# A change to a kernel

A Trainium2 kernel in raw Bass. Each change is traced through the code before it is run; then its result is given, and at the end why.

## The inputs

The reference program's inputs, by name, type and shape:

~~~text
L0_attn_a_x: float32 [16, 256, 128]
L0_attn_a_Wq: float32 [128, 128]
L0_attn_a_bq: float32 [128]
L0_attn_a_Wk: float32 [128, 128]
L0_attn_a_bk: float32 [128]
L0_attn_a_Wv: float32 [128, 128]
L0_attn_a_bv: float32 [128]
L0_attn_a_Wp: float32 [128, 128]
L0_attn_a_bp: float32 [128]
L0_attn_b_Wq: float32 [128, 128]
L0_attn_b_bq: float32 [128]
L0_attn_b_Wk: float32 [128, 128]
L0_attn_b_bk: float32 [128]
L0_attn_b_Wv: float32 [128, 128]
L0_attn_b_bv: float32 [128]
L0_attn_b_Wo: float32 [128, 128]
L0_attn_b_bo: float32 [128]
L0_attn_b_rel_emb: float32 [257, 8]
L0_ffn_gate_weight: float32 [8, 128]
L0_ffn_w1: float32 [8, 512, 128]
L0_ffn_b1: float32 [8, 512]
L0_ffn_w2: float32 [8, 128, 512]
L0_ffn_b2: float32 [8, 128]
~~~

## The kernel

This version passes the check below. Parts that the changes do not touch are left out, as marked.

~~~python
from contextlib import ExitStack
import concourse.bass as bass
from concourse import mybir
F32 = mybir.dt.float32
F16 = mybir.dt.float16
I32 = mybir.dt.int32
ALU = mybir.AluOpType
ACT = mybir.ActivationFunctionType
AX = mybir.AxisListType
P = 128
B, T, D = 16, 256, 128
NT = B * T
TILES = NT // P
HEADS, DH = 16, 8
G = 4
SLOTS = HEADS // G
KH = T // P
NB = 2
PAIRS = B // NB
GT = NB * T
QH = T // 2
QCOLS = NB * HEADS * QH
EXPERTS, HID = 8, 512
HC = HID // P
BLOCKS = NT // 512
GATED = 4 * 128 * 6
EPS = 1e-5
REL = 2 * T - 1
REL_MAX = 128
MROW = 24
MSCALE = 256.0
SCALE = float(DH) ** -0.5
ONE = 2
BLK = 10
# ... lines 35 to 45 left out
        self.ready = sem("ready")
# ... lines 47 to 68 left out
        self.qm = sem("qm")
# ... lines 70 to 88 left out
        self.at = sem("at")
# ... lines 90 to 93 left out
    def __init__(self, sem):
        self.cnt = sem("cnt")
        self.tot = sem("tot")
        self.step = sem("step")
        self.gate = sem("gate")
# ... lines 99 to 107 left out
        self.mm1 = sem("mm1")
        self.high = sem("high")
        self.gelu = sem("gelu")
        self.gated = sem("gated")
        self.b2_used = sem("b2_used")
        self.mm2 = sem("mm2")
        self.low = sem("low")
        self.begun = [self.gelu, self.gated, self.b2_used, self.mm2, self.low]
def network(nc, x, wa, wb, bias_a, bias_b, bv_a, bv_b, bp_a, bp_b, rel, masks, ident, gate, w1, b1, w2, b2, out):
    with ExitStack() as ctx:
        def sb(name, shape, dt):
            return ctx.enter_context(nc.sbuf_tensor(name, shape, dt))
# ... lines 120 to 143 left out
        share = sb("share", [P, 16384], F16)
        w1h, w1l, w2h, w2l = (share[:, 4096 * n:4096 * n + 4096] for n in range(4))
        qm = [share[:, 8192 * n:8192 * n + 8192] for n in range(2)]
# ... lines 147 to 185 left out
        ps = ctx.enter_context(nc.psum_tensor("ps", [P, 8, 512], F32))
        def region(u):
            return ps[:, 2 + u % 3, :]
        def sem(phase):
            return lambda name: ctx.enter_context(nc.semaphore(f"{phase}_{name}"))
        su = Setup(sem("setup"))
        LN = [LayerNorm(sem(f"ln{n}")) for n in range(4)]
        AT = [Attention(sem(f"attn{n}")) for n in "ab"]
        TH = [Threshold(sem(f"thr{n}")) for n in range(2)]
        FF = [Experts(sem(f"ffn{n}")) for n in range(2)]
        out_done = ctx.enter_context(nc.semaphore("out_done"))
        block = ctx.enter_context(nc.Block())
        def heads(cols, b, slot):
            return cols.rearrange("p (g b s q) -> p g b s q", g=G, b=NB, s=SLOTS)[:, :, b, slot, :]
        def since(eng, sem, n):
            if not isinstance(n, int) or n > 0:
                eng.wait_ge(sem, n)
        @block.sync
        def _(sp):
            for n in range(4):
                sp.dma_start(xs[:, 1024 * n:1024 * n + 1024], x[:, 1024 * n:1024 * n + 1024]).then_inc(su.x, 16)
            for dst, src in ((ident32, ident), (mask, masks), (qkb[0], bias_a), (qkb[1], bias_b), (bv[0], bv_a),
                             (bv[1], bv_b), (bp[0], bp_a), (bp[1], bp_b), (gt32, gate), (b1s, b1), (b2s, b2)):
                sp.dma_start(dst[:], src).then_inc(su.consts, 16)
            for dst, src in ((rawa, wa), (rawb, wb), (rawr, rel)):
                sp.dma_start(dst, src).then_inc(su.weights, 16)
            for s in FF:
                for sem in s.begun:
                    sp.sem_inc(sem, ONE)
            for a in range(2):
                s = AT[a]
                if a == 0:
                    for dst, src in ((raw1, w1), (raw2, w2)):
                        sp.dma_start(dst, src).then_inc(FF[0].raw, 16)
                with sp.Fori(0, PAIRS // 2) as i:
                    for k in range(4):
                        sp.wait_ge(s.m3h, 4 * i + k + 1)
                        dst = qm[k // 2][MROW:MROW + 1, k % 2 * QCOLS:(k % 2 + 1) * QCOLS]
                        sp.dma_start(dst.rearrange("p (k q) -> p k q", q=32), m3h[:]).then_inc(s.m_row, 16)
                if a == 1:
                    sp.wait_ge(s.s2, 32 * PAIRS)
                    for dst, src in ((raw1, w1), (raw2, w2)):
                        sp.dma_start(dst, src).then_inc(FF[1].raw, 16)
            sp.wait_ge(FF[1].gated, ONE + BLOCKS * EXPERTS)
            for n in range(4):
                sp.dma_start(out[:, 1024 * n:1024 * n + 1024], xs[:, 1024 * n:1024 * n + 1024]).then_inc(out_done, 16)
            sp.wait_ge(out_done, 64)
        QUERIES = range(4)
        KEYS_VALUES = range(4, 10)
        def beside(p, qh, projections, rel_on):
            t, pn = 2 * p + qh + 1, p + 1 + qh
            return [("relative", k, t) for k in range(16)] * rel_on + [("first", k, t) for k in range(16)] \
                + [("project", k, pn) for k in projections[:2]] + [("maxima", 0, t)] \
                + [("project", k, pn) for k in projections[2:]]
        def before(rel_on):
            return [("project", k, 0) for k in range(10)] + beside(0, -1, [], rel_on) + [("project", k, 1) for k in QUERIES]
        def portion(v, part, items, projections):
            early, late = len(projections[:2]), len(projections[2:])
            n = len(items) - early - late - 1
            if v < 6:
                c = 2 * v + part
                return range(n * c // 12, n * (c + 1) // 12 + (early + 1 if c == 11 else 0))
            n += early + 1
            return range(n + late * (v - 6) // 2, n + late * (v - 5) // 2) if part else []
        def bank(n):
            return ps[:, (0, 1, 5)[n % 3], :]
        def opening(work, count, first, rest):
            first(0)
            first(1)
            for n in (0, 1):
                rest(n)
                first(n + 2)
            for n in range(10):
                work(n)
            for n in range(2, 8):
                rest(n)
                if n < 6:
                    first(n + 2)
            for n in range(10, count):
                work(n)
        def closing(v, first, rest, lag):
            if v >= lag and v - lag < 7:
                first(v - lag)
            if v >= lag + 2:
                rest(v - lag - 2)
        def pe_setup(pe):
            pe.wait_ge(su.consts, 176)
            pe.wait_ge(su.weights, 48)
            for k in range(2 * BLK):
                raw = rawa if k < BLK else rawb
                if k == 0:
                    pe.wait_ge(su.binar, 1)
                if k >= 2:
                    pe.wait_ge(su.evac, k - 1)
                kk = k % BLK
                nc.tensor.transpose(ps[:, k % 2, 0:P], raw[:, kk * P:kk * P + P], ident32[:]).then_inc(su.tr, 1)
        def pe_ln(pe, s, after):
            banks = (0, 1) if after else (6, 7)
            def transposes(n):
                j = n % 2
                pe.wait_ge(s.normed, n + 1)
                pe.wait_ge(s.normed2, n + 1)
                since(pe, s.low, n - 1)
                for t in range(4):
                    m = nc.tensor.transpose(ps[:, banks[j], t * P:t * P + P], xn[after][:, j, t * P:t * P + P],
                                            ident32[:])
                m.then_inc(s.tr, 1)
            def logits(n):
                if not after:
                    return
                pe.wait_ge(s.low, n + 1)
                for t in range(4):
                    k = n * 4 + t
                    o = ps[:, 5, k * EXPERTS:(k + 1) * EXPERTS]
                    nc.tensor.matmul(o, xh[:, k * P:k * P + P], gth[:], start=True, stop=False)
                    nc.tensor.matmul(o, xh[:, k * P:k * P + P], gtl[:], start=False, stop=False)
                    m = nc.tensor.matmul(o, xl[:, k * P:k * P + P], gth[:], start=False, stop=True)
                m.then_inc(s.logit, 1)
            return transposes, logits
        def pe_attn(pe, a):
# ... lines 306 to 318 left out
            def prep(o, k, p):
                if k < 8:
# ... lines 321 to 323 left out
                    nc.tensor.matmul(o, wth[a][:, w], xl[:, tok], start=False, stop=False)
                    nc.tensor.matmul(o, wtl[a][:, w], xh[:, tok], start=False, stop=True).then_inc(s.proj, 1)
                else:
                    for j in range(2):
# ... lines 328 to 364 left out
            def max_transpose(o, t):
                pe.wait_ge(s.r2, t + 1)
                nc.tensor.transpose(o[:, 0:P], r2[:], ident32[:]).then_inc(s.rt, 1)
            def work(items, n, p, par, qh):
                if n >= 3:
                    left(*items[n - 3])
                kind, k, x = items[n]
                if kind == "project":
                    prep(bank(n), k, x)
                elif kind == "relative":
                    relative(bank(n), k, p, par, qh)
                elif kind == "first":
                    first_pass(bank(n), k, p, par, qh)
                else:
                    max_transpose(bank(n), x)
            def second_pass(v, t, par, qh):
# ... lines 381 to 385 left out
                for kh in range(KH):
# ... lines 387 to 389 left out
                    elif u >= 3:
                        pe.wait_ge(s.exp, 16 * t + u - 2)
                    scores(region(u), b, slot, kh, par, qh, True).then_inc(s.s2, 1)
            def pv(v, t, p, par):
                b, slot = v // 4, v % 4
# ... lines 395 to 412 left out
            def back_transpose(n):
                pe.wait_ge(s.a, n + 1)
                nc.tensor.transpose(ps[:, 7, 0:P], asb[:], ident32[:]).then_inc(s.at, 1)
            def project(n):
                pe.wait_ge(s.at_copy, n + 1)
                nc.tensor.matmul(ps[:, 7, 0:P], ats[:], wpt[a][:], start=True, stop=True).then_inc(s.pp, 1)
            def step(p, par, qh, projections, first=False, last=False):
                t = 2 * p + qh
                pn, parn, qn = (p, par, 1) if qh == 0 else (p + 1, 1 - par, 0)
                items = beside(p, qh, projections, rel_on)
                for v in range(8):
                    second_pass(v, t, par, qh)
                    if v == 0 and not last:
                        if qh == 0:
                            pe.wait_ge(s.evac, 8 * PAIRS if isinstance(p, int) and p == PAIRS - 1 else 8 * p + 12)
                        else:
                            pe.wait_ge(s.v_out, 4 * (p + 2))
                    for part in range(2):
                        if part == 0 and not first:
                            if v == 0:
                                pv(7, t - 1, p if qh else p - 1, par if qh else 1 - par)
                            if v == 1:
                                out_transpose(2 * t - 1)
                            if v == 2:
                                back_transpose(2 * t - 1)
                            if v == 3:
                                project(2 * t - 1)
                        if part == 0 and v == 5:
                            out_transpose(2 * t)
                        if part == 1 and v:
                            pv(v - 1, t, p, par)
                        if part == 1 and v == 6:
                            back_transpose(2 * t)
                        if part == 1 and v == 7:
                            project(2 * t)
                        for n in portion(v, part, items, projections) if not last else []:
                            work(items, n, pn, parn, qn)
                    if last:
                        closing(v, *next_ln, 1)
            items = before(rel_on)
            def begin(n):
                if n == 0:
                    pe.wait_ge(LN[2 * a].low, 1)
                if items[n] == ("project", 0, 1):
                    pe.wait_ge(LN[2 * a].low, 8)
                work(items, n, 0, 0, 0)
            next_ln = pe_ln(pe, LN[2 * a + 1], 1)
            opening(begin, len(items), *pe_ln(pe, LN[2 * a], 0))
            step(0, 0, 0, KEYS_VALUES, first=True)
            with pe.Fori(0, PAIRS // 2 - 1) as i:
                for par in range(2):
                    step(2 * i + par, par, 1, QUERIES)
                    step(2 * i + par + 1, 1 - par, 0, KEYS_VALUES)
            step(PAIRS - 2, 0, 1, [])
# ... lines 467 to 478 left out
        def pe_threshold(pe, s):
            pe.wait_ge(s.cnt, 1)
            nc.tensor.matmul(ps[:, 6, 0:1], ones16[:], cnt[:, 0:1], start=True, stop=True).then_inc(s.tot, 1)
            with pe.Fori(0, 15) as i:
                pe.wait_ge(s.cnt, 3 * i + 4)
                nc.tensor.matmul(ps[:, 6, 0:3], ones16[:], cnt[:], start=True, stop=True).then_inc(s.tot, 1)
            pe.wait_ge(s.cnt, 47)
            nc.tensor.matmul(ps[:, 6, 0:1], ones16[:], cnt[:, 0:1], start=True, stop=True).then_inc(s.tot, 1)
        def pe_ffn(pe, s, ln):
            def up(i, e):
                for c in range(HC):
                    n = HC * (EXPERTS * i + e) + c
                    since(pe, s.gelu, ONE + n - HC + 1)
                    w = slice(e * HID + c * P, e * HID + c * P + P)
                    tok = bass.ds(i * 512, 512)
                    nc.tensor.matmul(ps[:, c, :], w1h[:, w], xh[:, tok], start=True, stop=False)
                    nc.tensor.matmul(ps[:, c, :], w1h[:, w], xl[:, tok], start=False, stop=False)
                    nc.tensor.matmul(ps[:, c, :], w1l[:, w], xh[:, tok], start=False, stop=True).then_inc(s.mm1, 1)
            def down(i, e):
                n = EXPERTS * i + e
                hi, lo = ((hh, hl), (hh2, hl2))[e % 2]
                pe.wait_ge(s.low, ONE + HC * (n + 1))
                pe.wait_ge(s.high, HC * (n + 1))
                pe.wait_ge(s.gated, ONE + n - 1)
                for t in range(4):
                    for c in range(HC):
                        h = slice(c * 512 + t * P, c * 512 + t * P + P)
                        w = slice((e * HC + c) * P, (e * HC + c + 1) * P)
                        o = ps[:, 4 + e % 2, t * P:t * P + P]
                        nc.tensor.matmul(o, hi[:, h], w2h[:, w], start=c == 0, stop=False)
                        nc.tensor.matmul(o, hi[:, h], w2l[:, w], start=False, stop=False)
                        m = nc.tensor.matmul(o, lo[:, h], w2h[:, w], start=False, stop=c == HC - 1)
                m.then_inc(s.mm2, 1)
            def tokens(i, last):
                for e in range(1, EXPERTS + 1 - last):
                    up(i + e // EXPERTS, e % EXPERTS)
                    if e == 2:
                        pe.wait_ge(s.gst, i + 1)
                        pe.wait_ge(s.b2_used, ONE + i)
                        for t in range(4):
                            m = nc.tensor.transpose(ps[0:EXPERTS, 6, t * P:t * P + P],
                                                    gst[:, t * EXPERTS:(t + 1) * EXPERTS], ident32[:])
                        m.then_inc(s.gT, 1)
                    if e == 3:
                        pe.wait_ge(s.gTs, i + 1)
                        for t in range(4):
                            m = nc.tensor.matmul(ps[:, 7, t * P:t * P + P], gtt[:, t * P:t * P + P], b2s[:],
                                                 start=True, stop=True)
                        m.then_inc(s.b2, 1)
                    down(i, e - 1)
            pe.wait_ge(ln.low, 8)
            pe.wait_ge(ln.logit_out, 1)
            pe.wait_ge(s.w_high, 2)
            pe.wait_ge(s.w_low, 2)
            up(0, 0)
            with pe.Fori(0, BLOCKS - 1) as i:
                tokens(i, False)
            tokens(BLOCKS - 1, True)
            down(BLOCKS - 1, EXPERTS - 1)
        @block.tensor
        def _(pe):
            pe_setup(pe)
            pe.wait_ge(su.evac, 2 * BLK)
            pe.wait_ge(su.split, 1)
            pe_attn(pe, 0)
            pe_threshold(pe, TH[0])
            pe_ffn(pe, FF[0], LN[1])
            pe_attn(pe, 1)
            pe_threshold(pe, TH[1])
            pe_ffn(pe, FF[1], LN[3])
        def act_columns(act, s, k, tiles):
            act.wait_ge(s.col, k + 1)
            nc.scalar.activation(lnv[:, 3, tiles], lnv[:, 2, tiles], ACT.Sqrt).then_inc(s.sqrt, 1)
            act.wait_ge(s.cols, k + 1)
        def act_ln(act, s, after):
            banks = (0, 1) if after else (6, 7)
            def normalise(n):
                since(act, s.tr, n - 1)
                for t in range(2, 4):
                    k = n * 4 + t
                    m = nc.scalar.activation(xn[after][:, n % 2, t * P:t * P + P], xs[:, k * P:k * P + P], ACT.Identity,
                                             bias=lnv[:, 3, k:k + 1], scale=lnv[:, 7, k:k + 1])
                m.then_inc(s.normed2, 1)
            def high(n):
                act.wait_ge(s.tr, n + 1)
                nc.scalar.activation(xh[:, n * 512:n * 512 + 512], ps[:, banks[n % 2], :], ACT.Copy).then_inc(s.high, 1)
            return normalise, high
        def act_attn(act, a):
            s = AT[a]
            rel_on = a == 1
            def evacuate(o, k, p):
                act.wait_ge(s.proj, 8 * p + k + 1)
                since(act, s.split, 8 * p + k - 3)
                nc.scalar.activation(x32[:, k % 4, :], o, ACT.Identity, bias=qkb[a][:, k:k + 1])\
                  .then_inc(s.evac, 1)
            def relative_high(o, u, t, qh):
# ... lines 575 to 581 left out
                nc.scalar.activation(dst, src, ACT.Copy).then_inc(s.e_high, 1)
            def work(items, n, qh):
                kind, k, x = items[n]
                if kind == "project" and k < 8:
                    evacuate(bank(n), k, x)
                elif kind == "relative":
                    relative_high(bank(n), k, x, qh)
# ... lines 589 to 595 left out
            def out_copy(n):
                act.wait_ge(s.pv, 4 * (n + 1))
                since(act, s.ot, n)
                nc.scalar.activation(osb[:], ps[:, 6, :], ACT.Copy).then_inc(s.o_copy, 1)
            def back_copy(n):
                act.wait_ge(s.at, n + 1)
                nc.scalar.activation(ats[:], ps[:, 7, 0:P], ACT.Copy).then_inc(s.at_copy, 1)
            def step(p, par, qh, projections, first=False, last=False):
                t = 2 * p + qh
                items = beside(p, qh, projections, rel_on)
                for v in range(8):
                    exponential(v, t)
                    if not first:
                        if v == 0:
                            out_copy(2 * t - 1)
                        if v == 2:
                            back_copy(2 * t - 1)
                    for part in range(2):
                        if part == 1 and v == 4:
                            out_copy(2 * t)
                        if part == 1 and v == 6:
                            back_copy(2 * t)
                        for n in portion(v, part, items, projections) if not last else []:
                            work(items, n, 1 - qh)
                    if last:
                        if v == 0:
                            act_columns(act, LN[2 * a + 1], 0, slice(0, TILES - 4))
                        closing(v, *next_ln, 0)
            items = before(rel_on)
            next_ln = act_ln(act, LN[2 * a + 1], 1)
            act_columns(act, LN[2 * a], 0, slice(0, TILES))
            opening(lambda n: work(items, n, 0), len(items), *act_ln(act, LN[2 * a], 0))
            step(0, 0, 0, KEYS_VALUES, first=True)
            with act.Fori(0, PAIRS // 2 - 1) as i:
                for par in range(2):
                    step(2 * i + par, par, 1, QUERIES)
                    step(2 * i + par + 1, 1 - par, 0, KEYS_VALUES)
            step(PAIRS - 2, 0, 1, [])
            step(PAIRS - 1, 1, 0, [])
            step(PAIRS - 1, 1, 1, [], last=True)
            out_copy(4 * PAIRS - 1)
            back_copy(4 * PAIRS - 1)
            next_ln[1](6)
            act_columns(act, LN[2 * a + 1], 1, slice(TILES - 4, TILES))
            for stage in next_ln:
                stage(7)
        def act_ffn(act, s):
            def gelu(i, e):
                for c in range(HC):
                    n = HC * (EXPERTS * i + e) + c
                    act.wait_ge(s.mm1, n + 1)
                    since(act, s.low, ONE + n - HC + 1)
                    nc.scalar.activation(h32[:, c * 512:c * 512 + 512], ps[:, c, :], ACT.Gelu_apprx_tanh,
                                         bias=b1s[:, e * HC + c:e * HC + c + 1]).then_inc(s.gelu, 1)
            gelu(0, 0)
            with act.Fori(0, BLOCKS - 1) as i:
                for e in range(1, EXPERTS + 1):
                    gelu(i + e // EXPERTS, e % EXPERTS)
            for e in range(1, EXPERTS):
                gelu(BLOCKS - 1, e)
        @block.scalar
        def _(act):
            act.wait_ge(su.weights, 48)
            act.wait_ge(su.ones, 5)
            nc.scalar.activation(sg, rawa, ACT.Sign).then_inc(su.sign, 1)
            for a in range(2):
                act_attn(act, a)
                act.wait_ge(FF[a].raw, 32)
                act.wait_ge(AT[a].s2, 32 * PAIRS)
                nc.scalar.activation(w1h, raw1, ACT.Copy).then_inc(FF[a].w_high, 1)
                nc.scalar.activation(w2h, raw2, ACT.Copy).then_inc(FF[a].w_high, 1)
                act_ffn(act, FF[a])
        def dve_setup(v):
            nc.vector.memset(vp[0][:], 0.0).then_inc(su.ones, 1)
            nc.vector.memset(vp[1][:], 0.0).then_inc(su.ones, 1)
            nc.vector.memset(ones16[:], 1.0).then_inc(su.ones, 1)
            v.wait_ge(su.ones, 3)
            for n in range(2):
                nc.vector.memset(vp[n][:].rearrange("p (n c) -> p n c", c=32)[:, :, 8:9], 1.0).then_inc(su.ones, 1)
            v.wait_ge(su.x, 64)
            with v.Fori(0, 4) as i:
                for k in range(8):
                    statistics(8 * i + k, LN[0])
            v.wait_ge(su.weights, 48)
            v.wait_ge(su.consts, 176)
            nc.vector.tensor_copy(ident16[:], ident32[:]).then_inc(su.alpha, 1)
            nc.vector.tensor_reduce(alpha[:], rawa.rearrange("p (n c) -> p n c", c=P), AX.X, ALU.add,
                                    apply_absolute_value=True).then_inc(su.alpha, 1)
            v.wait_ge(su.alpha, 2)
            nc.vector.tensor_scalar(alpha[:], alpha[:], 1.0 / D, None, ALU.mult).then_inc(su.alpha, 1)
            v.wait_ge(su.sign, 1)
            v.wait_ge(su.alpha, 3)
            nc.vector.tensor_tensor(sg, sg, rawa, ALU.subtract).then_inc(su.alpha, 1)
            v.wait_ge(su.alpha, 4)
            nc.vector.tensor_tensor(rawa, rawa, sg, ALU.add).then_inc(su.alpha, 1)
            v.wait_ge(su.alpha, 5)
            blocks = rawa.rearrange("p (n c) -> p n c", c=P)
            nc.vector.tensor_tensor(blocks, blocks, alpha[:].unsqueeze(2).broadcast_to([P, BLK, P]), ALU.mult)\
              .then_inc(su.binar, 1)
            for k in range(2 * BLK):
                a, kk = k // BLK, k % BLK
                v.wait_ge(su.tr, k + 1)
                src = ps[:, k % 2, 0:P]
                if kk < 9:
                    w = slice(kk * P, kk * P + P)
                    nc.vector.tensor_copy(wth[a][:, w], src).then_inc(su.alpha, 1)
                    v.wait_ge(su.alpha, 6 + 9 * a + kk)
                    nc.vector.tensor_tensor(wtl[a][:, w], src, wth[a][:, w], ALU.subtract).then_inc(su.evac, 1)
                else:
                    nc.vector.tensor_copy(wpt[a][:], src).then_inc(su.evac, 1)
            n = 5 + 18
            for hi, lo, raw in ((gth, gtl, gt32[:]),):
                nc.vector.tensor_copy(hi[:], raw).then_inc(su.alpha, 1)
                n += 1
                v.wait_ge(su.alpha, n)
                nc.vector.tensor_tensor(lo[:], raw, hi[:], ALU.subtract).then_inc(su.alpha, 1)
                n += 1
            nc.vector.tensor_copy(tmp16[:, 0:REL], rawr).then_inc(su.alpha, 1)
            n += 1
            v.wait_ge(su.alpha, n)
            nc.vector.scalar_tensor_tensor(out=relh[:], in0=tmp16[:, 0:REL], scalar=mask[:, 1:2], in1=rawr,
                                           op0=ALU.mult, op1=ALU.add).then_inc(su.split, 1)
        def statistics(k, s):
            nc.vector.bn_stats(stats[:, bass.ds(k, 1), :].rearrange("p a b -> p (a b)"), xs[:, bass.ds(k * P, P)])\
              .then_inc(s.stats, 1)
        def dve_columns(v, s, k, tiles):
            v.wait_ge(s.stats, tiles.stop)
            n = [11 * k]
            def link(m):
                n[0] += 1
                m.then_inc(s.rstd, 1)
                v.wait_ge(s.rstd, n[0])
            me, ve, mo, vo = (stats[:, tiles, j] for j in (1, 2, 4, 5))
            c = [lnv[:, j, tiles] for j in range(8)]
            link(nc.vector.tensor_tensor(c[0], me, mo, ALU.add))
            link(nc.vector.tensor_tensor(c[1], me, mo, ALU.subtract))
            link(nc.vector.tensor_tensor(c[4], ve, vo, ALU.add))
            link(nc.vector.tensor_scalar(c[0], c[0], 0.5, None, ALU.mult))
            link(nc.vector.tensor_tensor(c[1], c[1], c[1], ALU.mult))
            link(nc.vector.tensor_scalar(c[4], c[4], 1.0 / D, EPS, ALU.mult, ALU.add))
            nc.vector.scalar_tensor_tensor(out=c[2], in0=c[1], scalar=0.25, in1=c[4], op0=ALU.mult, op1=ALU.add)\
              .then_inc(s.col, 1)
            v.wait_ge(s.sqrt, k + 1)
            link(nc.vector.reciprocal(c[5], c[3]))
            v.wait_ge(s.col, k + 1)
            link(nc.vector.tensor_tensor(c[6], c[5], c[5], ALU.mult))
            link(nc.vector.tensor_tensor(c[6], c[6], c[2], ALU.mult))
            link(nc.vector.tensor_scalar(c[6], c[6], -0.5, 1.5, ALU.mult, ALU.add))
            link(nc.vector.tensor_tensor(c[7], c[6], c[5], ALU.mult))
            nc.vector.scalar_tensor_tensor(out=c[3], in0=c[0], scalar=-1.0, in1=c[7], op0=ALU.mult, op1=ALU.mult)\
              .then_inc(s.cols, 1)
        def dve_ln(v, s, after):
            banks = (0, 1) if after else (6, 7)
            def normalise(n):
                since(v, s.tr, n - 1)
                for t in range(2):
                    k = n * 4 + t
                    m = nc.vector.tensor_scalar(xn[after][:, n % 2, t * P:t * P + P], xs[:, k * P:k * P + P],
                                                lnv[:, 0, k:k + 1], lnv[:, 7, k:k + 1], ALU.subtract, ALU.mult)
                m.then_inc(s.normed, 1)
            def low(n):
                v.wait_ge(s.high, n + 1)
                nc.vector.tensor_tensor(xl[:, n * 512:n * 512 + 512], ps[:, banks[n % 2], :],
                                        xh[:, n * 512:n * 512 + 512], ALU.subtract).then_inc(s.low, 1)
            return normalise, low
        def dve_attn(v, a):
# ... lines 762 to 793 left out
            def reduce(o, w, t):
# ... lines 795 to 797 left out
                nc.vector.tensor_reduce(dst, o.rearrange("p (g q k) -> p g q k", g=G, k=32), AX.X, ALU.max,
                                        apply_transpose=True).then_inc(s.s1_used, 1)
                if w == 15:
                    v.wait_ge(s.s1_used, 16 * (t + 1))
                    nc.vector.tensor_tensor(r2[:], rmax[:, 0, :], rmax[:, 1, :], ALU.max).then_inc(s.r2, 1)
            def maxima(o, t):
                v.wait_ge(s.rt, t + 1)
                nc.vector.tensor_reduce(m3[:], o[:, 0:P].rearrange("p (k q) -> p q k", k=4), AX.X, ALU.max)\
                  .then_inc(s.m3, 1)
                v.wait_ge(s.m3, t + 1)
                nc.vector.tensor_scalar(m3h[:], m3[:], -1.0 / MSCALE, None, ALU.mult).then_inc(s.m3h, 1)
            def work(items, n, par, qh):
                kind, k, x = items[n]
                if kind == "project":
                    prep(bank(n), k, x, par)
                elif kind == "relative":
                    relative_low(bank(n), k, x, qh)
                elif kind == "first":
                    reduce(bank(n), k, x)
                else:
                    maxima(bank(n), x)
# ... lines 819 to 825 left out
            def residual(n, tile):
                v.wait_ge(s.pp, n + 1)
                xc = xs[:, bass.ds(tile * P, P)]
                nc.vector.tensor_tensor(xc, xc, ps[:, 7, 0:P], ALU.add).then_inc(s.x_new, 1)
            def after(n, tile):
                v.wait_ge(s.x_new, n + 1)
                statistics(tile, LN[2 * a + 1])
            def step(p, par, qh, projections, first=False, last=False):
                t = 2 * p + qh
                items = beside(p, qh, projections, rel_on)
                for c in range(8):
                    if not first:
                        if c == 1:
                            normalise(2 * t - 1)
                        if c == 3:
                            residual(2 * t - 1, 4 * (p if qh else p - 1) + 2 + (1 - qh))
                        if c in (1, 4):
                            after(2 * t - 2 + c // 4, 4 * (p if qh else p - 1) + c // 2 + (1 - qh))
                    if c == 5:
                        normalise(2 * t)
                    for part in range(2):
                        row = list(portion(c, part, items, projections)) if not last else []
                        if projections and row and items[row[-1]][0] == "maxima":
                            row[-2:] = reversed(row[-2:])
                        for n in row:
                            work(items, n, par if qh else 1 - par, 1 - qh)
                    if last:
                        if c == 0:
                            v.wait_ge(s.qm, 8 * PAIRS)
                            dve_columns(v, LN[2 * a + 1], 0, slice(0, TILES - 4))
                        closing(c, *next_ln, 0)
                    if c == 7:
                        residual(2 * t, 4 * p + qh)
            items = before(rel_on)
            next_ln = dve_ln(v, LN[2 * a + 1], 1)
            dve_columns(v, LN[2 * a], 0, slice(0, TILES))
            opening(lambda n: work(items, n, items[n][2], 0), len(items), *dve_ln(v, LN[2 * a], 0))
            v.wait_ge(s.bias, 4)
            step(0, 0, 0, KEYS_VALUES, first=True)
            with v.Fori(0, PAIRS // 2 - 1) as i:
                for par in range(2):
                    step(2 * i + par, par, 1, QUERIES)
                    step(2 * i + par + 1, 1 - par, 0, KEYS_VALUES)
# ... lines 869 to 877 left out
            for stage in next_ln:
                stage(7)
            v.wait_ge(LN[2 * a + 1].logit, 8)
            nc.vector.tensor_copy(lg[:], ps[:, 5, 0:TILES * EXPERTS]).then_inc(LN[2 * a + 1].logit_out, 1)
        def dve_threshold(v, s):
            n = [0]
            def link(m):
                n[0] += 1
                m.then_inc(s.step, 1)
                v.wait_ge(s.step, n[0])
            neg, sgn, need, kth, reached = (tv[:, k:k + 1] for k in range(5))
            digits = tv[:, 5:8]
            have, got = ti[:, 0:1], ti[:, 1:2]
            cand, place, nxt = ti[:, 2:5], ti[:, 5:8], ti[:, 8:11]
            total = NT * EXPERTS
            nc.vector.tensor_scalar(junk[0], lg[:], 0.0, 0.0, ALU.is_lt, ALU.add, accum_out=cnt[:, 0:1]).then_inc(s.cnt, 1)
            v.wait_ge(s.tot, 1)
            link(nc.vector.tensor_scalar(neg, ps[:, 6, 0:1], float(GATED), None, ALU.is_ge))
            link(nc.vector.tensor_scalar(sgn, neg, -2.0, 1.0, ALU.mult, ALU.add))
            link(nc.vector.tensor_scalar(need, neg, float(2 * GATED - total - 1), float(total - GATED + 1),
                                         ALU.mult, ALU.add))
            link(nc.vector.tensor_scalar(zt, lg[:], sgn, None, ALU.mult))
            link(nc.vector.memset(have, 0))
            for k in range(3):
                link(nc.vector.memset(tv[:, 5 + k:6 + k], float((k + 1) * 2 ** 29)))
            link(nc.vector.tensor_copy(cand, digits))
            base = n[0]
            with v.Fori(0, 5) as i:
                for r in (3 * i, 3 * i + 1, 3 * i + 2):
                    v.wait_ge(s.step, base + 7 * r)
                    for k in range(3):
                        nc.vector.tensor_scalar(junk[k], zt, cand[:, k:k + 1].bitcast(F32), 0.0, ALU.is_ge, ALU.add,
                                                accum_out=cnt[:, k:k + 1]).then_inc(s.cnt, 1)
                    nc.vector.tensor_scalar(place, digits, 0.25, None, ALU.mult).then_inc(s.step, 1)
                    v.wait_ge(s.step, base + 7 * r + 1)
                    nc.vector.tensor_tensor(nxt, place, have.broadcast_to([P, 3]), ALU.bitwise_or).then_inc(s.step, 1)
                    v.wait_ge(s.tot, r + 2)
                    nc.vector.tensor_scalar(flags[:], ps[:, 6, 0:3], need, 0.0, ALU.is_ge, ALU.add, accum_out=reached)\
                      .then_inc(s.step, 1)
                    v.wait_ge(s.step, base + 7 * r + 3)
                    nc.vector.tensor_scalar(got, reached, digits[:, 0:1], None, ALU.mult).then_inc(s.step, 1)
                    v.wait_ge(s.step, base + 7 * r + 4)
                    nc.vector.tensor_tensor(cand, nxt, got.broadcast_to([P, 3]), ALU.bitwise_or).then_inc(s.step, 1)
                    nc.vector.tensor_tensor(have, have, got, ALU.bitwise_or).then_inc(s.step, 1)
                    nc.vector.tensor_scalar(digits, digits, 0.25, None, ALU.mult).then_inc(s.step, 1)
            n[0] = base + 7 * 15
            v.wait_ge(s.step, n[0])
            nc.vector.tensor_scalar(junk[0], zt, cand[:, 1:2].bitcast(F32), 0.0, ALU.is_ge, ALU.add,
                                    accum_out=cnt[:, 0:1]).then_inc(s.cnt, 1)
            v.wait_ge(s.tot, 17)
            link(nc.vector.tensor_scalar(got, ps[:, 6, 0:1], need, None, ALU.is_ge))
            link(nc.vector.tensor_tensor(have, have, got, ALU.bitwise_or))
            link(nc.vector.tensor_scalar(kth, have.bitcast(F32), sgn, None, ALU.mult))
            nc.vector.scalar_tensor_tensor(out=lg[:], in0=lg[:], scalar=kth, in1=lg[:], op0=ALU.is_ge, op1=ALU.mult)\
              .then_inc(s.gate, 1)
            v.wait_ge(s.gate, 1)
        def dve_ffn(v, s, ln):
            def split(i, e):
                n = EXPERTS * i + e
                hi, lo = ((hh, hl), (hh2, hl2))[e % 2]
                v.wait_ge(s.mm2, ONE + n - 1)
                for c in range(HC):
                    v.wait_ge(s.high, HC * n + c + 1)
                    w = slice(c * 512, c * 512 + 512)
                    nc.vector.tensor_tensor(lo[:, w], h32[:, w], hi[:, w], ALU.subtract).then_inc(s.low, 1)
            def gated(i, e):
                v.wait_ge(s.mm2, ONE + EXPERTS * i + e + 1)
                v.wait_ge(s.gated, ONE + EXPERTS * i + e)
                if e == 0:
                    v.wait_ge(s.gst, i + 1)
                if e == 3:
                    v.wait_ge(s.b2_used, ONE + i + 1)
                for t in range(4):
                    xc = xs[:, bass.ds(i * 512 + t * P, P)]
                    m = nc.vector.scalar_tensor_tensor(out=xc, in0=ps[:, 4 + e % 2, t * P:t * P + P],
                                                       scalar=gst[:, t * EXPERTS + e:t * EXPERTS + e + 1], in1=xc,
                                                       op0=ALU.mult, op1=ALU.add)
                m.then_inc(s.gated, 1)
                if e == EXPERTS - 1 and ln:
                    v.wait_ge(s.gated, ONE + EXPERTS * (i + 1))
                    for t in range(4):
                        statistics(4 * i + t, ln)
            def tokens(i, last):
                v.wait_ge(s.gated, ONE + EXPERTS * i)
                nc.vector.tensor_copy(gst, lg[:, bass.ds(i * 32, 32)]).then_inc(s.gst, 1)
                for e in range(1, EXPERTS + 1 - last):
                    split(i + e // EXPERTS, e % EXPERTS)
                    if e == 2:
                        v.wait_ge(s.gT, i + 1)
                        nc.vector.tensor_copy(gtt, ps[0:EXPERTS, 6, :]).then_inc(s.gTs, 1)
                    gated(i, e - 1)
                    if e == 3:
                        v.wait_ge(s.b2, i + 1)
                        v.wait_ge(s.gated, ONE + EXPERTS * i + 3)
                        xc = xs[:, bass.ds(i * 512, 512)]
                        nc.vector.tensor_tensor(xc, xc, ps[:, 7, :], ALU.add).then_inc(s.b2_used, 1)
            split(0, 0)
            with v.Fori(0, BLOCKS - 1) as i:
                tokens(i, False)
            tokens(BLOCKS - 1, True)
            gated(BLOCKS - 1, EXPERTS - 1)
        @block.vector
        def _(v):
            dve_setup(v)
            dve_attn(v, 0)
            v.wait_ge(LN[1].logit_out, 1)
            dve_threshold(v, TH[0])
            dve_ffn(v, FF[0], LN[2])
            v.wait_ge(FF[0].gated, ONE + BLOCKS * EXPERTS)
            dve_attn(v, 1)
            v.wait_ge(LN[3].logit_out, 1)
            dve_threshold(v, TH[1])
            dve_ffn(v, FF[1], None)
        @block.gpsimd
        def _(pool):
            nc.gpsimd.memset(zero32[:], 0.0).then_inc(su.ready, 1)
            nc.gpsimd.memset(zero16[:], 0.0).then_inc(su.ready, 1)
            for a in range(2):
                s = AT[a]
                if a:
                    pool.wait_ge(FF[0].mm2, ONE + BLOCKS * EXPERTS)
                nc.gpsimd.memset(share[:], 0.0).then_inc(su.ready, 1)
                pool.wait_ge(su.ready, 3 + a)
                def blocks(p, par):
                    since(pool, s.s2, 32 * (p - 1))
                    pool.wait_ge(s.split, 8 * p + SLOTS)
                    for qh in range(2):
                        for g in range(G):
                            rows = slice(32 * g, 32 * g + 32)
                            o = qh * QCOLS + g * QCOLS // G
                            for b in range(NB):
                                src = qs[rows, :].rearrange("p (s b h q) -> p s b h q", s=SLOTS, b=NB, h=2)[:, :, b, qh, :]
                                dst = qm[par][rows, o + b * SLOTS * QH:o + (b + 1) * SLOTS * QH].rearrange(
                                    "p (s q) -> p s q", s=SLOTS)
                                m = nc.gpsimd.tensor_tensor(
                                    dst, src, zero16[rows, :].unsqueeze(2).broadcast_to([32, SLOTS, QH]), ALU.add)
                            if g == 0:
                                nc.gpsimd.memset(qm[par][rows, o + QCOLS // G:o + QCOLS], 0.0)
                            m.then_inc(s.qm, 1)
                blocks(0, 0)
                pool.wait_ge(LN[2 * a].normed, 8)
                pool.wait_ge(LN[2 * a].normed2, 8)
                pool.wait_ge(s.qm, 8)
                for n in range(4):
                    xc = xs[:, 1024 * n:1024 * n + 1024].rearrange("p (t c) -> p t c", c=P)
                    nc.gpsimd.tensor_tensor(xc, xc, bp[a][:].unsqueeze(1).broadcast_to([P, 8, P]), ALU.add)\
                      .then_inc(s.bias, 1)
                pool.wait_ge(s.bias, 4)
                blocks(1, 1)
                with pool.Fori(1, PAIRS // 2) as i:
                    blocks(2 * i, 0)
                    blocks(2 * i + 1, 1)
                pool.wait_ge(FF[a].w_high, 2)
                nc.gpsimd.tensor_tensor(w1l, raw1, w1h, ALU.subtract).then_inc(FF[a].w_low, 1)
                nc.gpsimd.tensor_tensor(w2l, raw2, w2h, ALU.subtract).then_inc(FF[a].w_low, 1)
                f = FF[a]
                with pool.Fori(0, BLOCKS) as i:
                    for e in range(EXPERTS):
                        n = EXPERTS * i + e
                        hi = (hh, hh2)[e % 2]
                        pool.wait_ge(f.mm2, ONE + n - 1)
                        for c in range(HC):
                            w = slice(c * 512, c * 512 + 512)
                            pool.wait_ge(f.gelu, ONE + HC * n + c + 1)
                            nc.gpsimd.tensor_tensor(hi[:, w], h32[:, w], zero32[:].broadcast_to([P, 512]), ALU.add)\
                              .then_inc(f.high, 1)
def kernel(**inputs):
# ... lines 1045 to 1048 left out
    def heads_rows(w):
        n = w.shape[1]
        r = w.reshape(SLOTS, G, DH, n)
        z = np.zeros((SLOTS, G, DH, n), w.dtype)
        return np.concatenate([r, r, r, z], axis=2).reshape(SLOTS, P, n).transpose(1, 0, 2)
    def weights(pre, last):
        q, k, v, p = (g[f"{pre}_W{n}"] for n in ("q", "k", "v", last))
        blocks = [heads_rows(q), heads_rows(k), v[:, None, :], p[:, None, :]]
        return np.ascontiguousarray(np.concatenate(blocks, axis=1).reshape(P, BLK * P))
    def qk_bias(pre):
        q = heads_rows(g[f"{pre}_bq"][:, None])[:, :, 0]
        k = heads_rows(g[f"{pre}_bk"][:, None])[:, :, 0].copy()
        k[MROW, :] = MSCALE
        return np.ascontiguousarray(np.concatenate([q, k], axis=1))
# ... lines 1063 to 1066 left out
    rel = np.tile(np.concatenate([rel, rel, rel, np.zeros_like(rel)], axis=0), (G, 1))
    arrays = {
# ... lines 1069 to 1071 left out
        "bv_a": np.tile(g["L0_attn_a_bv"][None, :], (P, 1)), "bv_b": np.tile(g["L0_attn_b_bv"][None, :], (P, 1)),
        "bp_a": np.tile(g["L0_attn_a_bp"][None, :], (P, 1)), "bp_b": np.tile(g["L0_attn_b_bo"][None, :], (P, 1)),
# ... lines 1074 to 1082 left out
    for name in list(arrays):
        arrays[name] = np.ascontiguousarray(arrays[name])
        args.append(nc.dram_tensor(name, arrays[name].shape, F32, kind="ExternalInput").ap())
    args.append(nc.dram_tensor("out", (P, NT), F32, kind="ExternalOutput").ap())
# ... lines 1087 to 1091 left out
~~~

## The check

Each version is built for the chip and then run in the instruction-level simulator with its race detector on. The run must end, and the outputs must be finite and agree with the reference within bounds. A version can fail by a data race, a semaphore race, a deadlock, NaN or inf, wrong values, a read of memory that it has not written, or a refusal by the build. The simulator fills memory that was never written with NaN and refuses most reads of bytes that still belong to an earlier tile.

## Change 1, to the kernel above

~~~diff
--- before.py
+++ after.py
@@ -249,20 +249,34 @@
             return range(n + late * (v - 6) // 2, n + late * (v - 5) // 2) if part else []
         def bank(n):
             return ps[:, (0, 1, 5)[n % 3], :]
-        def opening(work, count, first, rest):
-            first(0)
-            first(1)
-            for n in (0, 1):
-                rest(n)
-                first(n + 2)
+        def opening(a, work, count, first, rest, last_columns):
+            if a == 0:
+                for n in (0, 1):
+                    first(n)
+                for n in (0, 1):
+                    rest(n)
+                    first(n + 2)
             for n in range(10):
                 work(n)
-            for n in range(2, 8):
-                rest(n)
-                if n < 6:
-                    first(n + 2)
+            if a == 0:
+                for n in range(2, 8):
+                    rest(n)
+                    if n < 6:
+                        first(n + 2)
+            else:
+                last_columns()
+                first(7)
+                rest(7)
             for n in range(10, count):
                 work(n)
+        def between(e, first, rest):
+            if e >= 5:
+                rest(2 * e - 10)
+                rest(2 * e - 9)
+            if e >= 4:
+                first(2 * e - 8)
+                if e < 7:
+                    first(2 * e - 7)
         def closing(v, first, rest, lag):
             if v >= lag and v - lag < 7:
                 first(v - lag)
@@ -453,11 +467,13 @@
             def begin(n):
                 if n == 0:
                     pe.wait_ge(LN[2 * a].low, 1)
+                if a and n == 2:
+                    pe.wait_ge(FF[0].gated, ONE + BLOCKS * EXPERTS)
                 if items[n] == ("project", 0, 1):
                     pe.wait_ge(LN[2 * a].low, 8)
                 work(items, n, 0, 0, 0)
             next_ln = pe_ln(pe, LN[2 * a + 1], 1)
-            opening(begin, len(items), *pe_ln(pe, LN[2 * a], 0))
+            opening(a, begin, len(items), *pe_ln(pe, LN[2 * a], 0), lambda: None)
             step(0, 0, 0, KEYS_VALUES, first=True)
             with pe.Fori(0, PAIRS // 2 - 1) as i:
                 for par in range(2):
@@ -484,7 +500,7 @@
                 nc.tensor.matmul(ps[:, 6, 0:3], ones16[:], cnt[:], start=True, stop=True).then_inc(s.tot, 1)
             pe.wait_ge(s.cnt, 47)
             nc.tensor.matmul(ps[:, 6, 0:1], ones16[:], cnt[:, 0:1], start=True, stop=True).then_inc(s.tot, 1)
-        def pe_ffn(pe, s, ln):
+        def pe_ffn(pe, s, ln, next_ln):
             def up(i, e):
                 for c in range(HC):
                     n = HC * (EXPERTS * i + e) + c
@@ -511,6 +527,9 @@
                 m.then_inc(s.mm2, 1)
             def tokens(i, last):
                 for e in range(1, EXPERTS + 1 - last):
+                    if last and next_ln and e >= 5:
+                        next_ln[0](2 * e - 10)
+                        next_ln[0](2 * e - 9)
                     up(i + e // EXPERTS, e % EXPERTS)
                     if e == 2:
                         pe.wait_ge(s.gst, i + 1)
@@ -535,6 +554,8 @@
                 tokens(i, False)
             tokens(BLOCKS - 1, True)
             down(BLOCKS - 1, EXPERTS - 1)
+            if next_ln:
+                next_ln[0](6)
         @block.tensor
         def _(pe):
             pe_setup(pe)
@@ -542,10 +563,10 @@
             pe.wait_ge(su.split, 1)
             pe_attn(pe, 0)
             pe_threshold(pe, TH[0])
-            pe_ffn(pe, FF[0], LN[1])
+            pe_ffn(pe, FF[0], LN[1], pe_ln(pe, LN[2], 0))
             pe_attn(pe, 1)
             pe_threshold(pe, TH[1])
-            pe_ffn(pe, FF[1], LN[3])
+            pe_ffn(pe, FF[1], LN[3], None)
         def act_columns(act, s, k, tiles):
             act.wait_ge(s.col, k + 1)
             nc.scalar.activation(lnv[:, 3, tiles], lnv[:, 2, tiles], ACT.Sqrt).then_inc(s.sqrt, 1)
@@ -623,8 +644,10 @@
                         closing(v, *next_ln, 0)
             items = before(rel_on)
             next_ln = act_ln(act, LN[2 * a + 1], 1)
-            act_columns(act, LN[2 * a], 0, slice(0, TILES))
-            opening(lambda n: work(items, n, 0), len(items), *act_ln(act, LN[2 * a], 0))
+            if a == 0:
+                act_columns(act, LN[0], 0, slice(0, TILES))
+            opening(a, lambda n: work(items, n, 0), len(items), *act_ln(act, LN[2 * a], 0),
+                    lambda: act_columns(act, LN[2], 1, slice(TILES - 4, TILES)))
             step(0, 0, 0, KEYS_VALUES, first=True)
             with act.Fori(0, PAIRS // 2 - 1) as i:
                 for par in range(2):
@@ -639,7 +662,7 @@
             act_columns(act, LN[2 * a + 1], 1, slice(TILES - 4, TILES))
             for stage in next_ln:
                 stage(7)
-        def act_ffn(act, s):
+        def act_ffn(act, s, next_ln):
             def gelu(i, e):
                 for c in range(HC):
                     n = HC * (EXPERTS * i + e) + c
@@ -653,6 +676,12 @@
                     gelu(i + e // EXPERTS, e % EXPERTS)
             for e in range(1, EXPERTS):
                 gelu(BLOCKS - 1, e)
+                if next_ln:
+                    if e == 4:
+                        act_columns(act, LN[2], 0, slice(0, TILES - 4))
+                    between(e, *next_ln)
+            if next_ln:
+                next_ln[1](6)
         @block.scalar
         def _(act):
             act.wait_ge(su.weights, 48)
@@ -664,7 +693,7 @@
                 act.wait_ge(AT[a].s2, 32 * PAIRS)
                 nc.scalar.activation(w1h, raw1, ACT.Copy).then_inc(FF[a].w_high, 1)
                 nc.scalar.activation(w2h, raw2, ACT.Copy).then_inc(FF[a].w_high, 1)
-                act_ffn(act, FF[a])
+                act_ffn(act, FF[a], None if a else act_ln(act, LN[2], 0))
         def dve_setup(v):
             nc.vector.memset(vp[0][:], 0.0).then_inc(su.ones, 1)
             nc.vector.memset(vp[1][:], 0.0).then_inc(su.ones, 1)
@@ -858,8 +887,10 @@
                         residual(2 * t, 4 * p + qh)
             items = before(rel_on)
             next_ln = dve_ln(v, LN[2 * a + 1], 1)
-            dve_columns(v, LN[2 * a], 0, slice(0, TILES))
-            opening(lambda n: work(items, n, items[n][2], 0), len(items), *dve_ln(v, LN[2 * a], 0))
+            if a == 0:
+                dve_columns(v, LN[0], 0, slice(0, TILES))
+            opening(a, lambda n: work(items, n, items[n][2], 0), len(items), *dve_ln(v, LN[2 * a], 0),
+                    lambda: dve_columns(v, LN[2], 1, slice(TILES - 4, TILES)))
             v.wait_ge(s.bias, 4)
             step(0, 0, 0, KEYS_VALUES, first=True)
             with v.Fori(0, PAIRS // 2 - 1) as i:
@@ -931,7 +962,7 @@
             nc.vector.scalar_tensor_tensor(out=lg[:], in0=lg[:], scalar=kth, in1=lg[:], op0=ALU.is_ge, op1=ALU.mult)\
               .then_inc(s.gate, 1)
             v.wait_ge(s.gate, 1)
-        def dve_ffn(v, s, ln):
+        def dve_ffn(v, s, ln, next_ln):
             def split(i, e):
                 n = EXPERTS * i + e
                 hi, lo = ((hh, hl), (hh2, hl2))[e % 2]
@@ -971,23 +1002,29 @@
                         v.wait_ge(s.gated, ONE + EXPERTS * i + 3)
                         xc = xs[:, bass.ds(i * 512, 512)]
                         nc.vector.tensor_tensor(xc, xc, ps[:, 7, :], ALU.add).then_inc(s.b2_used, 1)
+                    if last and ln:
+                        if e == 4:
+                            dve_columns(v, ln, 0, slice(0, TILES - 4))
+                        between(e, *next_ln)
             split(0, 0)
             with v.Fori(0, BLOCKS - 1) as i:
                 tokens(i, False)
             tokens(BLOCKS - 1, True)
             gated(BLOCKS - 1, EXPERTS - 1)
+            if ln:
+                next_ln[1](6)
         @block.vector
         def _(v):
             dve_setup(v)
             dve_attn(v, 0)
             v.wait_ge(LN[1].logit_out, 1)
             dve_threshold(v, TH[0])
-            dve_ffn(v, FF[0], LN[2])
+            dve_ffn(v, FF[0], LN[2], dve_ln(v, LN[2], 0))
             v.wait_ge(FF[0].gated, ONE + BLOCKS * EXPERTS)
             dve_attn(v, 1)
             v.wait_ge(LN[3].logit_out, 1)
             dve_threshold(v, TH[1])
-            dve_ffn(v, FF[1], None)
+            dve_ffn(v, FF[1], None, None)
         @block.gpsimd
         def _(pool):
             nc.gpsimd.memset(zero32[:], 0.0).then_inc(su.ready, 1)
@@ -995,10 +1032,10 @@
             for a in range(2):
                 s = AT[a]
                 if a:
-                    pool.wait_ge(FF[0].mm2, ONE + BLOCKS * EXPERTS)
-                nc.gpsimd.memset(share[:], 0.0).then_inc(su.ready, 1)
-                pool.wait_ge(su.ready, 3 + a)
-                def blocks(p, par):
+                    pool.wait_ge(FF[0].mm1, BLOCKS * EXPERTS * HC)
+                nc.gpsimd.memset(qm[0], 0.0).then_inc(su.ready, 1)
+                pool.wait_ge(su.ready, 3 + 2 * a)
+                def blocks(p, par, fresh=False):
                     since(pool, s.s2, 32 * (p - 1))
                     pool.wait_ge(s.split, 8 * p + SLOTS)
                     for qh in range(2):
@@ -1011,19 +1048,23 @@
                                     "p (s q) -> p s q", s=SLOTS)
                                 m = nc.gpsimd.tensor_tensor(
                                     dst, src, zero16[rows, :].unsqueeze(2).broadcast_to([32, SLOTS, QH]), ALU.add)
-                            if g == 0:
+                            if g == 0 and not fresh:
                                 nc.gpsimd.memset(qm[par][rows, o + QCOLS // G:o + QCOLS], 0.0)
                             m.then_inc(s.qm, 1)
-                blocks(0, 0)
+                blocks(0, 0, True)
+                pool.wait_ge(s.qm, 8)
+                if a:
+                    pool.wait_ge(FF[0].mm2, ONE + BLOCKS * EXPERTS)
+                nc.gpsimd.memset(qm[1], 0.0).then_inc(su.ready, 1)
                 pool.wait_ge(LN[2 * a].normed, 8)
                 pool.wait_ge(LN[2 * a].normed2, 8)
-                pool.wait_ge(s.qm, 8)
                 for n in range(4):
                     xc = xs[:, 1024 * n:1024 * n + 1024].rearrange("p (t c) -> p t c", c=P)
                     nc.gpsimd.tensor_tensor(xc, xc, bp[a][:].unsqueeze(1).broadcast_to([P, 8, P]), ALU.add)\
                       .then_inc(s.bias, 1)
                 pool.wait_ge(s.bias, 4)
-                blocks(1, 1)
+                pool.wait_ge(su.ready, 4 + 2 * a)
+                blocks(1, 1, True)
                 with pool.Fori(1, PAIRS // 2) as i:
                     blocks(2 * i, 0)
                     blocks(2 * i + 1, 1)
~~~

### Trace

1. Hunks, in order.
 - `opening`: gains `a` and `last_columns`; for a=1 only stage 7 of the layer norm stays there. New `between(e, first, rest)`.
 - `begin`: new PE wait on `FF[0].gated` at item 2 (bank 5).
 - `pe_ffn`: transposes of LN[2] before `up` in the last block, number 6 after the last `down` (banks 6 and 7, xn[0]).
 - `act_attn`, `act_ffn`: LN[2] columns for tiles 0..27 after gelu e=4, then `between`, then `high(6)`; columns 28..31 in `opening`.
 - `dve_attn`, `dve_ffn`: the same for DVE (lnv, xn[0], xl, semaphores normed, low, rstd, col, cols).
 - Pool: `memset(share)` becomes two memsets of qm[0] and qm[1], with `su.ready` 3..6; the second layer waits on mm1 first and mm2 later; `fresh` skips the zeroing in the first two blocks.

2. Constants: B=16, T=256, so NT=4096, TILES=32, PAIRS=8, BLOCKS=8, EXPERTS=8, HC=4. mm1 ends at 256. mm2 and gated end at ONE+64=66.

3. Are statistics for tiles 0..27 present when `dve_columns(v, ln, 0, slice(0, 28))` runs? `gated(i, 7)` issues four `statistics`, so blocks 0..6 give stats=28, equal to the wait on `tiles.stop`. The xs bytes are final there: `v.wait_ge(s.gated, ONE + EXPERTS * (i + 1))` precedes the statistics, and block 7 writes only columns 3584..4095. ACT's reads of xs follow cols ≥ 1, which is after the stats wait. The second call starts at `n = [11 * k]`. Counting links gives 3+3+1+4=11, so 11 to 22 matches; it waits for stats 32, supplied by gated(7,7), and for sqrt and col 2.

4. Can the column exchange lock up? DVE at e=4 has done split(7,4) and gated(7,3), then increments col and waits for sqrt. ACT reaches `act_columns` after gelu(7,4), which needs mm1 of up(7,4) and low of split(7,3). PE issues up(7,4) at e=4 and down(7,3) after it. None of these waits for the columns. ACT then waits for cols, which DVE supplies after sqrt. No cycle.

5. Stages by hand.
 - e=4: ACT and DVE run normalise 0 and 1 (`since` with -1 and 0, no wait).
 - PE e=5: transposes 0 and 1 wait for normed and normed2 of 1 and 2, both supplied at e=4, then up(7,5).
 - e=5: ACT high 0, 1 (tr 1, 2) and normalise 2, 3 (tr ≥ 1, 2); DVE low 0, 1 (high 1, 2) and normalise 2, 3, after gated(7,4), whose down(7,4) follows up(7,5).
 - PE e=6: transposes 2 and 3 need low 1 and 2.
 - e=6: high and low 2, 3; normalise 4, 5.
 - PE e=7: transposes 4 and 5 need low 3 and 4.
 - e=7: rest 4, 5 and first(6) only, as `if e < 7` blocks 7.
 - After the loop: PE transposes(6) follows down(7,7), needing normed 7 and low 5; ACT high(6) needs tr 7; DVE low(6) follows gated(7,7).
 - `opening` with a=1: stage 7 needs tr 6, normed 8, low 6, tr 8, high 8 in turn. Each engine runs items 0..9 before it, in the same order.
 Every number is used once and the engines agree.

6. Do banks 6 and 7 still hold FFN data at PE e=5? Bank 6 holds gT, read by DVE into gtt; PE waits `s.gTs, i + 1` at e=3. Bank 7 holds b2, read by the add that increments b2_used. gated(7,3) waits for b2_used ONE+8 before DVE's normalise, and PE waits on normed. ACT reads before DVE because low waits for high, and transposes(n) wait for low n-1. The PSUM collision rule in the Trainium skill, which forbids two engines on one bank and quadrant, is met by these waits.

7. Are xh and xl overwritten while the experts read them? up(7, e) reads columns 3584..4095; high 0..6 write columns 0..3583. The last reader of block 6 is up(6,7), earlier on PE than up(7,5), whose mm1 ACT has already awaited. Block 7 is rewritten by high(7) after tr 8, which PE issues after every up. xn[0] halves: normalise(n) waits for tr n-1, so transposes(n-2) are done. lnv: LN[1]'s last readers finished before its low 8, awaited by PE ahead of all experts.

8. Projections of layer 2 now start earlier. Item 0 uses bank 0 and item 1 bank 1, last read by gelu(7,7). down(7,7) waited for low ONE+256, and split waits for high, Pool's high waits for gelu, so those reads are over. Item 2 uses bank 5, read by gated(7,7). The added `pe.wait_ge(FF[0].gated, ONE + BLOCKS * EXPERTS)` closes that, and bank 4 also, used only later through `region`. Item 0 needs xh columns 0..511, low 1. Later pairs wait for low 8 at `("project", 0, 1)`.

9. ACT can now evacuate items 0 and 1 into x32 while DVE is still in gated(7,7). h32 readers have finished by then. Whether x32, gst, gtt or xn[0] share bytes is in left-out allocation lines; printed lines give no overlap, and that remains the exposure of this change.

10. Pool. `su.ready`: zero32 1, zero16 2, qm[0] 3, qm[1] 4, then 5 and 6. Waits 3, 4 and `3 + 2 * a`=5, `4 + 2 * a`=6 agree, and each covers every increment issued so far. qm[0] is `share[:, 0:8192]`, that is w1h and w1l; mm1=256 is the last read of both. qm[1] is w2h and w2l; mm2=66 ends those reads. Both memsets cover all 128 partitions.

11. Is the skipped zeroing needed? It clears row MROW and the off-diagonal columns before a first pass. With `fresh`, the whole half was just zeroed and ready awaited. The diagonal row 24 comes from qs, where `heads_rows` supplies zeros. SP writes row 24 of qm[0] only after m3h 1, and of qm[1] after m3h 3, the third maxima, which belongs to pair 1. first_pass is left out, so its wait on qm is not visible; the qm increments per block are unchanged in number and still come after the memset of the half that the block writes. The non-fresh blocks (p ≥ 2) still zero.

12. Pool order: blocks(0,0) needs split 4, produced by DVE in items 0..3 with no need of bias. The `qm` wait of 8 moved ahead; then mm2, the memset, normed and normed2 of 8, bias. Stage 7 does not depend on Pool's bias, and DVE waits for bias only after `opening`. No cycle. Bias adds to xs come after all normalisation reads.

13. Operands: memset of fp16 SBUF on Pool, transposes fp32 into PSUM, activation and tensor_tensor from PSUM are forms already used with the same shapes. With ln None the DVE additions are skipped, and with next_ln None the PE and ACT ones.

14. Weighing: no count, bank or order disagrees. The riskiest new access is PE's transpose into bank 7 during the last expert block, closed by `v.wait_ge(s.b2_used, ONE + i + 1)` ahead of normalise; next is item 2 in bank 5, closed by the added gated wait. A shared allocation behind the left-out lines would appear as a data race. The forecast is that the version passes.

Verdict before the run: it passes the check (chance of passing: 77 in 100).

### Result

The version passed the check.

## Why change 1 passed

A near version failed with a data race:

~~~text
RaceCondition: Serialization hazard (Pool instruction with Q7 core 0 writing SBUF partitions 32-47 then Pool instruction with Q7 core 2 writing SBUF partitions 32-47): the earlier instruction is Pool instruction #20 and engine Pool is only synchronized with Pool instructions through #7 when the current instruction issues; two Q7 cores both reading, or both writing, the same 16 SBUF partitions at the same time can corrupt data and hang the Pool engine (seen on trn2 hardware). Make the Pool engine wait for the earlier instruction's completion before it issues the current one.
Earlier instruction:
[cut]
~~~

From that version to this one:

~~~diff
--- before.py
+++ after.py
@@ -468,4 +468,6 @@
                 if n == 0:
                     pe.wait_ge(LN[2 * a].low, 1)
+                if a and n == 2:
+                    pe.wait_ge(FF[0].gated, ONE + BLOCKS * EXPERTS)
                 if items[n] == ("project", 0, 1):
                     pe.wait_ge(LN[2 * a].low, 8)
@@ -1051,4 +1053,5 @@
                             m.then_inc(s.qm, 1)
                 blocks(0, 0, True)
+                pool.wait_ge(s.qm, 8)
                 if a:
                     pool.wait_ge(FF[0].mm2, ONE + BLOCKS * EXPERTS)
@@ -1056,5 +1059,4 @@
                 pool.wait_ge(LN[2 * a].normed, 8)
                 pool.wait_ge(LN[2 * a].normed2, 8)
-                pool.wait_ge(s.qm, 8)
                 for n in range(4):
                     xc = xs[:, 1024 * n:1024 * n + 1024].rearrange("p (t c) -> p t c", c=P)
~~~

The riskiest place is Pool's new pair: `blocks(0, 0, True)` followed by `nc.gpsimd.memset(qm[1], 0.0)`. The block instructions work on `rows = slice(32 * g, 32 * g + 32)`, so their operands start at partition 32g and core 0 serves the first 16 of those rows. The memset starts at partition 0 and spans 128, so core 2 serves partitions 32-47. The bytes differ, since the blocks write qm[0], but two cores write the same 16 partitions. Pool's issue order does not hold the second back.

`pool.wait_ge(s.qm, 8)` directly after the blocks closes this: each of the eight (qh, g) groups increments qm on its last instruction, and the wait stands before the memset. In the near version that wait came only after the memset and the normed waits. Its message reports core 0 then core 2 writing partitions 32-47, which fits g=1 and the memset; instruction #20 is likely one of those blocks. In the parent the wait preceded the 128-partition bias adds, and no memset came between.

The other differing line, the PE wait on gated at item 2, guards bank 5 against `gated(7,7)`; no run shows its absence failing. The rule comes from the message; the Trainium skill's GPSIMD page supports the missing barrier between cores.

On a chip. No chip run of this version is shown, and a pass in the simulator leaves that open.

The trace in hindsight. The forecast was right, but the trace did not reach the risk the near version shows. Step 12 came closest: "the `qm` wait of 8 moved ahead" records the line, yet it is used only for order and deadlock; cores on shared partitions were never examined. Step 8 correctly found the bank 5 wait. Step 14 is false in "The riskiest new access is PE's transpose into bank 7": it is Pool's qm[1] memset after the 32-row blocks. Step 13 is inexact in "with the same shapes": the parent's memset covered the 16384 columns of `share`, while the new ones cover 8192 each. Recounted and sound: 11 links per column call, 28 statistics after seven blocks, mm1 256, mm2 and gated 66, su.ready 3 to 6. Steps 9 and 11 rested on left-out allocation and first_pass lines; the pass settles them for the simulator only.

To carry over. When a Pool instruction is inserted or moved, compare its start partition with that of the preceding unawaited Pool instructions; where different Q7 cores serve the same 16 partitions, a completion wait must stand between them even if the bytes differ.
